# A change to a kernel

A Trainium2 kernel in Tile. Each change is traced through the code before it is run; then its result is given, and at the end why.

## The inputs

From the reference program:

~~~python
kernel_name = 'mk_gnn_preln_d1_gnn_r8_06bf6d'
_drawn_inputs = setup_inputs
def setup_inputs(seed: int=0):
    np.random.seed(seed)
    _w = jnp.asarray
    def _rec_inputs():
        import jax
        import jax.numpy as jnp
        _gk = jax.random.key(seed)
        x = -0.0003713 + 1 * jax.random.normal(jax.random.fold_in(_gk, 1), (12500, 256), jnp.float32)
        _s = jax.random.randint(jax.random.fold_in(_gk, 2), (100000,), 0, 12500, jnp.int32)
        _d = jax.random.randint(jax.random.fold_in(_gk, 3), (100000,), 0, 12500, jnp.int32)
        _loop = jnp.arange(12500, dtype=jnp.int32)
        src = jnp.concatenate([_s, _d, _loop])
        dst = jnp.concatenate([_d, _s, _loop])
        _o = jnp.argsort(dst, stable=True)
        src = src[_o]
        dst = dst[_o]
        edge_type_8 = jax.random.randint(jax.random.fold_in(_gk, 12), (212500,), 0, 8, jnp.int32)
        return (x, src, dst, edge_type_8)
    x, src, dst, edge_type_8 = _rec_inputs()
    def _L0_gnn_setup():
        import jax, jax.numpy as jnp
        import numpy as np
        N_NODES = 6250
        N_EDGES = 100000
        IN_FEAT = 256
        OUT_FEAT = 256
        NUM_RELS = 8
        ALPHA = 0.5
        key = jax.random.key(seed)
        k1, k2, k3, k4, k5, k6 = jax.random.split(key, 6)
        x = jax.random.normal(k1, (N_NODES, IN_FEAT), dtype=jnp.float32)
        edge_index = jax.random.randint(k2, (2, N_EDGES), 0, N_NODES, dtype=jnp.int64)
        edge_type = jax.random.randint(k3, (N_EDGES,), 0, NUM_RELS, dtype=jnp.int64)
        gain = float(np.sqrt(2.0))
        lim_w = gain * float(np.sqrt(6.0 / (IN_FEAT + OUT_FEAT)))
        weight = jax.random.uniform(k4, (NUM_RELS, IN_FEAT, OUT_FEAT), dtype=jnp.float32, minval=-lim_w, maxval=lim_w)
        loop_weight = jax.random.uniform(k5, (IN_FEAT, OUT_FEAT), dtype=jnp.float32, minval=-lim_w, maxval=lim_w)
        h_bias = jnp.zeros((OUT_FEAT,), dtype=jnp.float32)
        return {'edge_index': edge_index, 'x': x, 'edge_type': edge_type, 'weight': weight, 'h_bias': h_bias, 'loop_weight': loop_weight}
    _L0_gnn_all = _L0_gnn_setup()
    _L0_gnn_in = {k: v for k, v in _L0_gnn_all.items() if k in ('weight', 'h_bias', 'loop_weight')}
    del _L0_gnn_all
    return {'x': x, 'src': src, 'dst': dst, 'edge_type_8': edge_type_8, 'L0_gnn_weight': _L0_gnn_in['weight'], 'L0_gnn_h_bias': _L0_gnn_in['h_bias'], 'L0_gnn_loop_weight': _L0_gnn_in['loop_weight']}
def setup_inputs(seed=0):
    import zlib
    import numpy as np
    out = dict(_drawn_inputs(seed))
    spreads = {'L0_gnn_h_bias': (0.0, 0.31)}
    factors = {}
    for name, (base, spread) in spreads.items():
        noise = np.random.default_rng([zlib.crc32(name.encode()), seed]).standard_normal(out[name].shape)
        drawn = base * np.exp(spread * noise) if base else spread * noise
        out[name] = jnp.asarray(drawn.astype(out[name].dtype))
    for name, factor in factors.items():
        out[name] = (out[name] * factor).astype(out[name].dtype)
    return out
~~~

## The kernel

This version passes the check below. Parts that the changes do not touch are left out, as marked.

~~~python
import dataclasses
from contextlib import ExitStack
import concourse.bass as bass
import concourse.tile as tile
from concourse import mybir
from concourse.masks import make_identity, make_lower_triangular
from concourse._compat import with_exitstack
F32 = mybir.dt.float32
BF16 = mybir.dt.bfloat16
U8 = mybir.dt.uint8
I32 = mybir.dt.int32
AF = mybir.ActivationFunctionType
ALU = mybir.AluOpType
AX = mybir.AxisListType
PSUM = bass.MemoryType.PSUM
DRAM = bass.MemoryType.DRAM
SYNC_DEP = mybir.DependencyInfo(mybir.DependencyClass.Sync, mybir.DependencyReason.DATA)
DVE = mybir.EngineType.DVE
SP = mybir.EngineType.SP
ACT = mybir.EngineType.Activation
P = 128
EPS = 1e-5
ALPHA = 0.5
# ... lines 24 to 30 stand in the diff
SHIFT = 6
LASTS = 22
PLACES = 32
TURNS = 256
NEAR = 8
WIN = 22
TAPER = 2
REACH = ((0, 13), (5, 17))
GROUP = 128
SLOTS = 6
CLEARED = 3
RING = GROUP * SLOTS
MSGS = 66
AHEAD = 64
STARTED = 24
STEEP = 2
NARROW = 170
SLOPE = 5
NEXT = 24
CLOSE = 8
SINGLE = 26
FETCH = 4
SOURCES = 32
# ... lines 54 to 60 stand in the diff
LEAD = 4
PAIR = 2
LAG = 1
BANKS = 4
DELAY = 6
REST = 3
SOON = 8
BATCH = 4
SHARED = 3
# ... lines 70 to 79 stand in the diff
OVERDUE = 24
REGS = 16
class Plan:
    def __init__(self, N, E):
        U = PAIR * P
        first = RAW * U
        self.NU = NU = -(-E // U) if E <= first else RAW + -(-(E - first) // EDGES)
        self.EU = E - (NU - 1) * U if E <= first else E - first - (NU - RAW - 1) * EDGES
        self.NB = NB = 1 + -(-max(0, NU - RAW) // P)
        self.NT = NU * PAIR - (1 if self.EU <= P else 0)
        self.rate = N / E * EDGES
        s = 6.5 * (E / 4) ** 0.5 + EDGES
        lines = [(U, 0), (EDGES, first - RAW * EDGES)]
        last = (1.05 * EDGES, 1.05 * (first - RAW * EDGES) - 0.05 * E - 0.8 * EDGES + s)
        self.low = [(a * N / E, (b - s) * N / E) for a, b in [*lines, last]]
# ... lines 95 to 99 left out
        self.NG = len(self.starts)
        self.last = [
            min([NU - 1, *(int((e + 2 - b) / a) + 1 for a, b in self.low)]) for e in self.ends]
        self.last[-1] = NU - 1
# ... lines 104 to 106 left out
        self.blocks = [
            [k for k in range(1, NB)
             if max(a * (RAW + P * (k - 1)) + b for a, b in self.low) <= e + NEAR
             and max(a * min(NU - 1, RAW + P * k - 1) + b for a, b in self.high) + WIN + LASTS + 2 >= s]
            for s, e in zip(self.starts[::XG], self.starts[XG::XG] + [N])]
        self.typed = min([q for q, b in enumerate(self.blocks) if b], default=len(self.blocks))
        assert XG * self.typed >= SLOTS
def general_path(tc, x, src, dst, etype, bias, out, h32, w, wl, ident):
    nc = tc.nc
    N, D = x.shape
    E = src.shape[0]
    KC = D // P
    R = w.shape[2] // D
    with tc.tile_pool(name="gd", bufs=1, space=DRAM) as gd, \
            tc.tile_pool(name="gc", bufs=1) as gc, \
            tc.tile_pool(name="gs", bufs=1) as gs, \
            tc.tile_pool(name="gp", bufs=1, space=PSUM) as gp:
        hx = gd.tile([N * R, D], F32, name="hx")
        acc = gd.tile([N + P, D], F32, name="gacc")
        before = gc.tile([P, P], F32, name="before")
        make_lower_triangular(nc, before, val=1.0, diag=False)
# ... lines 128 to 131 left out
        nc.sync.dma_start(
            bias_bc, bass.AP(tensor=bias.tensor, offset=bias.offset, ap=[[0, P], [1, D]]))
        def at(a, start, n):
            return a[start : start + n] if isinstance(start, int) else a[bass.ds(start, n)]
        def nodes(d0, n):
            hr = gs.tile([P, D], F32, name="g_hr")
            nc.sync.dma_start(hr[:n], at(h32, d0, n))
            xr = gs.tile([P, D], F32, name="g_xr")
            nc.sync.dma_start(xr[:n], at(x, d0, n))
            pt = gp.tile([P, KC, P], F32, name="g_pt")
            for c in range(KC):
                nc.tensor.transpose(pt[:, c, :n], hr[:n, c * P : (c + 1) * P], ident[:n, :n])
            ht = gs.tile([P, KC, P], F32, name="g_ht")
            nc.vector.tensor_copy(ht[:, :, :n], pt[:, :, :n])
            ph = gp.tile([P, D], F32, name="g_ph")
            for c in range(KC):
                nc.tensor.matmul(ph[:n], ht[:, c, :n], wl[:, c, :], start=(c == 0), stop=(c == KC - 1))
            nc.vector.tensor_add(xr[:n], xr[:n], ph[:n])
            nc.vector.tensor_add(xr[:n], xr[:n], bias_bc[:n])
            nc.sync.dma_start(at(acc, d0, n), xr[:n])
            hs = gs.tile([P, R, D], F32, name="g_hs")
            for r in range(R):
                pr = gp.tile([P, D], F32, name="g_pr")
                for c in range(KC):
                    nc.tensor.matmul(
                        pr[:n], ht[:, c, :n], w[:, c, r * D : (r + 1) * D],
                        start=(c == 0), stop=(c == KC - 1))
                nc.vector.tensor_copy(hs[:n, r, :], pr[:n])
            nc.sync.dma_start(
                at(hx.rearrange("(n r) d -> n r d", r=R), d0, n), hs[:n])
        def edges(e0, n):
            column = [[1, n], [1, 1]]
            c = {}
            for name, a in (("s", src), ("d", dst), ("t", etype)):
                i = gs.tile([P, 1], I32, name=f"g_{name}")
                nc.sync.dma_start(i[:n], at(a, e0, n).rearrange("(p q) -> p q", q=1))
# ... lines 168 to 183 left out
            of = gs.tile([P, 1], I32, name="g_of")
# ... lines 185 to 187 left out
            nc.gpsimd.indirect_dma_start(
                out=m[:n], out_offset=None, in_=hx[:, :],
                in_offset=bass.IndirectOffsetOnAxis(ap=of[:n, 0:1], axis=0))
# ... lines 191 to 205 left out
def kernel_body(
    ctx: ExitStack,
    tc: tile.TileContext,
    x: bass.AP,
    src: bass.AP,
    dst: bass.AP,
    etype: bass.AP,
    weight: bass.AP,
    bias: bass.AP,
    loop_weight: bass.AP,
    out: bass.AP,
):
    nc = tc.nc
    N, D = x.shape
    E = src.shape[0]
    R = weight.shape[0]
    KC = D // P
# ... lines 223 to 225 left out
    assert KC * R * WIN <= 512
    plan = Plan(N, E)
    NT = plan.NT
    U = PAIR * P
    NU = plan.NU
# ... lines 231 to 234 left out
    assert RAW <= P and RAW % REGS == 0 and WIDE - U < 1 << SB and SPAN < N and P % TURN == 0 and BEFORE + EDGES < WIDE
# ... lines 236 to 240 left out
    const = ctx.enter_context(tc.tile_pool(name="const", bufs=1))
    ident = const.tile([P, P], F32, name="ident")
    eps = const.tile([P, 1], F32, name="eps")
    ones = const.tile([P, 1], F32, name="ones")
    w = const.tile([P, KC, R * D], F32, name="w")
    wl = const.tile([P, KC, D], F32, name="wl")
    low = const.tile([P, NB], F32, name="low")
    high = const.tile([P, NB], F32, name="high")
    counts = const.tile([P, NB], F32, name="counts")
    line = const.tile([P, XG * GROUP], F32, name="line")
    ones_b = const.tile([P, P], BF16, name="ones_b")
    zero = const.tile([P, 1], F32, name="zero")
    unused = const.tile([P, D], F32, name="unused")
    steps = const.tile([P, 1], F32, name="steps")
    most = const.tile([P, 1], F32, name="most")
    limit = const.tile([P, 1], F32, name="limit")
    taper = const.tile([P, 2 * PAIR], F32, name="taper")
    flag = const.tile([1, 1], I32, name="flag")
    NK = -(-(N + plan.skew) // RING)
    wraps = const.tile([P, NK], F32, name="wraps")
    def row_of(u):
        return (0, u) if u < RAW else (1 + (u - RAW) // P, (u - RAW) % P)
    NARROWED = max(0, (row_of(NU - 1)[1] + 1 - TAPER) // PAIR * PAIR)
# ... lines 264 to 266 left out
    def place_of(t):
        u, i = divmod(t, PAIR)
        half = 0 if PAIR * u + 1 == NT else PAIR - 1 - i
        b, row = row_of(u)
        return b, half, row
    with ExitStack() as main:
        ring = main.enter_context(tc.tile_pool(name="ringp", bufs=1))
        acc = ring.tile([P, KC, R, RING + 2 * WIN], F32, name="acc")
        ep = main.enter_context(tc.tile_pool(name="ep", bufs=1))
        rowp = main.enter_context(tc.tile_pool(name="rowp", bufs=ROWS))
        idx = main.enter_context(tc.tile_pool(name="idx", bufs=2))
        cols = main.enter_context(tc.tile_pool(name="cols", bufs=2))
        small = main.enter_context(tc.tile_pool(name="small", bufs=4))
        msgs = main.enter_context(tc.tile_pool(name="msgs", bufs=MSGS // PAIR))
        ohs = main.enter_context(tc.tile_pool(name="ohs", bufs=2 + LEAD // QUAD))
        early = main.enter_context(tc.tile_pool(name="early", bufs=1))
        marks = main.enter_context(tc.tile_pool(name="marks", bufs=1))
        selves = main.enter_context(tc.tile_pool(name="selves", bufs=SLOTS + 1))
        types = main.enter_context(tc.tile_pool(name="types", bufs=2))
        ps_e = main.enter_context(tc.tile_pool(name="ps_e", bufs=1, space=PSUM))
        banks = [ps_e.tile([P, 512], F32, name=f"ps{i}") for i in range(BANKS)]
        ps_c = main.enter_context(tc.tile_pool(name="ps_c", bufs=1, space=PSUM))
        fixed = ps_c.tile([P, 512], F32, name="fixed")
        iota_f = fixed[:, :C]
        packed = fixed[:, C : C + WIDE].bitcast(I32)
        assert C + WIDE <= 512
        ps_d = main.enter_context(tc.tile_pool(name="ps_d", bufs=1, space=PSUM))
        pt = ps_d.tile([P, 512], F32, name="pt")
        ps_o = main.enter_context(tc.tile_pool(name="ps_o", bufs=1, space=PSUM))
# ... lines 296 to 302 stand in the diff
        landings = [tc.alloc_semaphore(f"landed{i}") for i in range(LANDINGS)]
        landed = {}
        state = {"h32": None}
        runs = {}
        def in_run(kind, i, last):
            name, count = runs.get(kind, (None, 0))
            key = f"{kind}{count}"
            if last:
                if name is not None:
                    tc.declare_fence(i.ins, group=key)
                runs[kind] = (None, count + 1)
            else:
                tc.no_tile_sem_insts.add(i.ins.name)
                tc.add_to_no_dep_group(key, i.ins)
                runs[kind] = (key, count)
            return i
        def load_indices(b):
            nat = {name: ep.tile([P, WIDE + 1], I32, name=f"nat_{name}") for name in "std"}
            if b == 0:
                for name, a in (("s", src), ("d", dst), ("t", etype)):
                    nc.sync.dma_start(nat[name][:, :U], bass.AP(
                        tensor=a.tensor, offset=a.offset, ap=[[U, P], [1, U]]))
                return nat
            rows_ = min(P, NU - RAW - (b - 1) * P)
            first = RAW * U + (b - 1) * P * EDGES
            begins = [first + r * EDGES - BEFORE for r in range(rows_)]
            full = sum(e + WIDE + 1 <= E for e in begins)
            spans = [first + k * SPAN for k in range(-(-rows_ // TURN))]
            nat["spans"] = small.tile([P, 2], I32, name="spans")
# ... lines 332 to 336 left out
            for name, a, more in (("s", src, 0), ("d", dst, 1), ("t", etype, 0)):
                if full:
                    nc.sync.dma_start(nat[name][:full, : WIDE + more], bass.AP(
                        tensor=a.tensor, offset=a.offset + begins[0],
                        ap=[[EDGES, full], [1, WIDE + more]]))
                for r in range(full, rows_):
# ... lines 343 to 347 left out
            for k, e in enumerate(spans):
                n = min(TURN, rows_ - k * TURN)
                both = 2 if e + SPAN < E else 1
                queue.dma_start(nat["spans"][k * TURN : k * TURN + n, :both], bass.AP(
                    tensor=dst.tensor, offset=dst.offset + e, ap=[[0, n], [SPAN, both]]))
            return nat
        def turned(got, cols, to):
            def turn():
                for i in range(PAIR):
                    half = slice(i * P, (i + 1) * P)
                    in_run("turns", nc.tensor.transpose(
                        pt[:, half], got[cols][:, half], ident), i == PAIR - 1)
            return [lambda: shared(
                turn, [(2, lambda: nc.vector.tensor_copy(to(), pt[:, :U]))], wait=SETTLE)]
        def work_tile(got, name, tag, dtype=F32):
            got[name] = ep.tile(
                [P, U if tag == 3 else WIDE], dtype, tag=f"work{tag}", name=name)
# ... lines 365 to 367 left out
        def kept_sources(b, got):
            def keep():
                single[b] = idx.tile([P, P], I32, name="single")
# ... lines 371 to 373 left out
        def compacted(got, bit, bits, n):
            def step(k):
                m = work_tile(got, "moves", 5, I32)[:, :n]
# ... lines 377 to 381 left out
        def sources(b, got):
            if b == 0:
                def copy():
                    nc.vector.tensor_copy(work_tile(got, "sf", 2)[:, :U], got["s"][:, :U])
                return [copy, *turned(
                    got, "sf", lambda: gidx.setdefault(b, idx.tile([P, U], I32, name="gidx")))]
# ... lines 388 to 390 left out
            def spans():
                got["from_"] = small.tile([P, 1], F32, name="from_")
                nc.vector.tensor_tensor(got["from_"], got["spans"][:, 0:1], steps, op=ALU.add)
# ... lines 394 to 396 left out
                nc.vector.tensor_scalar(
                    got["kept"], got["kept"], most, limit if b == NB - 1 else float(U),
                    op0=ALU.add, op1=ALU.min)
# ... lines 400 to 408 left out
            def codes():
                nc.vector.scalar_tensor_tensor(
                    got["code"], got["code"], float(R), got["t"][:, :WIDE], op0=ALU.mult, op1=ALU.add)
            def packs():
                nc.vector.scalar_tensor_tensor(
                    packed, got["s"][:, :WIDE], float(1 << (TB + SB)), got["code"],
                    op0=ALU.mult, op1=ALU.add)
            def unpacks():
                nc.vector.tensor_single_scalar(
                    work_tile(got, "from", 5, I32)[:, :U], packed[:, :U], TB + SB,
                    op=ALU.logical_shift_right)
                nc.vector.tensor_scalar(
                    work_tile(got, "sf", 2)[:, :U], got["from"][:, :U], 0.0, float(N - 1),
                    op0=ALU.max, op1=ALU.min)
                nc.vector.tensor_single_scalar(
                    work_tile(got, "rest", 3, I32)[:, :U], packed[:, :U], (1 << (TB + SB)) - 1,
                    op=ALU.bitwise_and)
            return [rises, spans, stays, shifts, codes, packs, *compacted(got, TB, SB, WIDE), unpacks,
                    *turned(got, "sf", lambda: gidx.setdefault(b, idx.tile([P, U], I32, name="gidx"))),
                    *kept_sources(b, got)]
        def last_edges(b, got):
# ... lines 430 to 443 left out
            def codes():
                nc.vector.scalar_tensor_tensor(
                    core(got, "rise"), core(got, "rise"), -2.0 * R, core(got, "t"),
                    op0=ALU.mult, op1=ALU.add)
            def packs():
                nc.vector.scalar_tensor_tensor(
                    packed[:, :EDGES], core(got, "rise"), 1.0, got["end"][:, :EDGES],
                    op0=ALU.add, op1=ALU.mult)
            def number():
                got["ends"] = small.tile([P, 1], F32, name="number")
                nc.vector.tensor_reduce(got["ends"], got["end"][:, :EDGES], AX.X, ALU.add)
                stops[b] = small.tile([P, 1], F32, name="ends")
                nc.vector.tensor_tensor(stops[b], firsts[b], got["ends"], op=ALU.add)
            def kept():
                nc.vector.tensor_single_scalar(
                    work_tile(got, "kinds", 5, I32)[:, :LASTS], packed[:, :LASTS], 2 * R - 1,
                    op=ALU.bitwise_and)
                loops[b] = small.tile([P, 2, PLACES + LASTS], BF16, name="loops")
                nc.vector.memset(loops[b][:, 0, LASTS:PLACES], 0.0)
                nc.vector.scalar_tensor_tensor(
                    loops[b][:, 0, :LASTS], line[:, :LASTS], got["ends"], got["kinds"][:, :LASTS],
                    op0=ALU.is_lt, op1=ALU.mult)
            def begins():
                at = small.tile([P, LASTS], I32, name="at")
                nc.vector.tensor_scalar(
                    at, line[:, :LASTS], firsts[b], float(plan.skew), op0=ALU.add, op1=ALU.add)
                nc.vector.tensor_single_scalar(at, at, TURNS - 1, op=ALU.bitwise_and)
# ... lines 471 to 476 stand in the diff
            halves = [(slice(i * P, (i + 1) * P), o, n)
                      for i, (o, n) in enumerate(REACH if b < NB - 1 or b else ((0, WIN), (0, WIN)))]
            tapered = b == NB - 1 and b > 0
            def bases():
                if b == 0:
                    got["first"] = got["d"][:, 0:1]
                else:
                    up = small.tile([P, 1], I32, name="up")
                    nc.vector.tensor_single_scalar(
                        up, got["rest"][:, 0:1], TB, op=ALU.logical_shift_right)
                    got["first"] = small.tile([P, 1], F32, name="first")
                    nc.vector.tensor_tensor(got["first"], up, got["from_"], op=ALU.add)
# ... lines 489 to 492 left out
            def plain():
                nc.vector.tensor_scalar(
                    work_tile(got, "col", 2)[:, :U], got["d"][:, :U], got["base"], None,
# ... lines 496 to 506 left out
            def plain_typed():
                nc.vector.scalar_tensor_tensor(
                    got["col"][:, :U], got["col"][:, :U], float(R), got["t"][:, :U],
                    op0=ALU.mult, op1=ALU.add)
            def plain_final():
                for h, o, _ in halves:
                    nc.vector.scalar_tensor_tensor(
                        got["col"][:, h], got["col"][:, h], float(1 - R * o), got["there"][:, h],
                        op0=ALU.add, op1=ALU.mult)
            def plain_sum():
                nc.vector.memset(counts[:, b : b + 1], 0.0)
                nc.vector.tensor_reduce(
                    counts[:RAW, b : b + 1], got["there"][:RAW, :U], AX.X, ALU.add)
            def offs():
                off = small.tile([P, 1], F32, name="off")
                nc.vector.tensor_tensor(off, got["from_"], got["base"], op=ALU.subtract)
                got["add"] = small.tile([P, PAIR], F32, name="add")
                for i, (_, o, _) in enumerate(halves):
                    nc.vector.tensor_scalar(
                        got["add"][:, i : i + 1], off, float(R),
                        taper[:, i : i + 1] if tapered else float(1 - R * o),
                        op0=ALU.mult, op1=ALU.add)
            def fits():
                fit = got["fit"] = small.tile([P, 1], F32, name="fit")
                nc.vector.tensor_reduce(fit, core(got, "stay"), AX.X, ALU.add)
                nc.vector.tensor_scalar(
                    fit, fit, got["ends"], float(EDGES), op0=ALU.add, op1=ALU.is_equal)
# ... lines 534 to 539 left out
                for i, least, greatest in (
                        (0, 0, WIN), (1, -NEAR, WIN), (2, 0, WIDE - U), (3, 0, WIDE - U)):
# ... lines 542 to 545 left out
            def there():
                nc.vector.tensor_scalar(
                    work_tile(got, "there", 1)[:, :U], line[:, :U], got["kept"], None, op0=ALU.is_lt)
            def moved():
                work_tile(got, "col", 2)
                for i, (h, _, _) in enumerate(halves):
                    nc.vector.tensor_scalar(
                        got["col"][:, h], got["rest"][:, h], got["add"][:, i : i + 1], 0.0,
                        op0=ALU.add, op1=ALU.max)
            def to():
                for i, (h, _, n) in enumerate(halves):
                    nc.vector.scalar_tensor_tensor(
                        got["there"][:, h], got["col"][:, h],
                        taper[:, PAIR + i : PAIR + i + 1] if tapered else float(n * R),
                        got["there"][:, h],
                        op0=ALU.is_le, op1=ALU.mult)
            def final():
                nc.vector.tensor_tensor(
                    got["col"][:, :U], got["col"][:, :U], got["there"][:, :U], op=ALU.mult)
# ... lines 565 to 615 left out
        def shared(first, then, ready=lambda: True, wait=0):
# ... lines 617 to 621 left out
            jobs.append((first, list(then), ready, done["tile"] + wait, done["step"]))
        def advance(t):
            if active:
                at, f, _ = active[0]
# ... lines 626 to 662 left out
        def moments(rows_, n, then, begun=None):
            if not bunch:
                bunch.append(small.tile([P, 2 * BATCH, 6], F32, name="stats") if begun is None else begun)
# ... lines 666 to 669 left out
            for row in rows_:
# ... lines 671 to 673 left out
                bunch.append(([row], n, None))
            bunch.append(([], n, then))
        def moments_by_scalar(stats, rows_, first):
            n = len(rows_)
            slots = stats[:, first : first + n, :]
            nc.vector.memset(slots, 0.0)
            for k, row in enumerate(rows_):
                nc.scalar.activation(
                    unused, row, AF.Identity, scale=1.0 / D, accum_out=slots[:, k, 1:2])
            for k, row in enumerate(rows_):
# ... lines 684 to 687 left out
        def close():
# ... lines 689 to 692 left out
            rows_ = [(row, n) for r, n, _ in parts for row in r]
            k = len(rows_)
            halves = stats[:, :k, :].rearrange("p k (h c) -> p k h c", h=2)
            both = small.tile([P, 2 * BATCH, 3], F32, name="both")
            nc.vector.tensor_tensor(both[:, :k, :], halves[:, :, 0, :], halves[:, :, 1, :], op=ALU.add)
# ... lines 698 to 702 left out
            nc.vector.tensor_tensor(spread[:, :k], spread[:, :k], both[:, :k, 2], op=ALU.add)
# ... lines 704 to 706 left out
            def after():
# ... lines 708 to 710 left out
                for j, (row, n) in enumerate(rows_):
                    nc.scalar.activation(
                        row, row, AF.Relu, bias=shift[:n, j : j + 1], scale=rstd[:n, j : j + 1])
                for _, _, then in parts:
                    if then is not None:
# ... lines 716 to 718 left out
        def load_rows(i):
            if i < len(pieces):
                _, k, n = pieces[i]
                j = i % STAGED - ROWS
                if j < 0:
                    xts[i] = rowp.tile([P, XG, D], F32, tag="rows", name="xt")
                else:
                    xts[i] = w.rearrange("p c (a k d) -> p (c a) k d", k=XG, d=D)[:, j, :, :]
                nc.sync.dma_start(xts[i][:n, :k, :], rows_of(x, i))
        def norm_rows(i):
            d, k, n = pieces[i]
            xt = xts.pop(i)
# ... lines 731 to 735 left out
        def room(t):
            both = msgs.tile([P, PAIR, D], F32, name="msg")
            for i in range(PAIR):
                msg[t + i] = both[:, i, :]
        def single_rows(t):
            return (t % SINGLE == SINGLE - 1 and t + 2 * NEAR < NT
                    and state["h32"] is not None and t // QUAD * QUAD >= state["h32"] + LATE + AHEAD)
        def begin_fetch(t):
            if t not in msg:
                room(t - t % PAIR)
            fetched[t] = len(fetched)
            for k, r in enumerate(range(0, P, SOURCES)):
                engine = SP if k in BY_SP else ACT
                fetches[engine].append((
                    done["tile"] + HOLD,
                    lambda r=r, engine=engine: load_sources(t, r, engine)))
        def gather(t):
            if t % PAIR == 0 and t not in msg:
                room(t)
            if t % QUAD:
                kind[t] = kind[t - 1]
            else:
                kind[t] = "h" if state["h32"] is not None and t >= state["h32"] + LATE else "x"
            table = {"h": h32, "x": x}[kind[t]]
            b, i, u = place_of(t)
            if single_rows(t) and t not in fetched and t - done["tile"] >= FAR:
                begin_fetch(t)
# ... lines 763 to 771 stand in the diff
                tc.no_tile_sem_insts.add(i.ins.name)
                tc.add_to_no_dep_group(f"landed{t}", i.ins)
            if "unit" in latest:
                tc.add_manual_dep(
                    i.ins, latest["unit"], SYNC_DEP, reason="no faster than the sums")
        def goal(t):
            lead = max(NEXT, AHEAD - max(0, t - NARROW) // SLOPE)
            lead = min(lead, max(CLOSE, (NT - t) // SLOPE))
            return min(t + lead + 1, STARTED + STEEP * (t // PAIR * PAIR))
        def load_sources(t, r0, engine):
            b, _, u = place_of(t)
            _, vals = nc.values_load_multi_w_load_instructions(
                single[b][u : u + 1, r0 : r0 + SOURCES], engines=[engine],
                min_val=0, max_val=(N - 1) * D * 4,
                skip_runtime_bounds_check_because="clamped to the table where they are computed")
            queue = {SP: nc.sync, ACT: nc.scalar}[engine]
            k = fetched[t]
            def fetch_row(i, v):
                j = queue.dma_start(
                    msg[t][r0 + i : r0 + i + 1, :].bitcast(U8), h32_bytes[:, bass.ds(v, D * 4)])
                j.then_inc(counters[k % COUNTERS], 16)
                tc.no_tile_sem_insts.add(j.ins.name)
                tc.add_to_no_dep_group(f"rows{t}", j.ins)
                if i == 0 and k >= COUNTERS:
                    tc.add_manual_dep(
                        j.ins, summed[k - COUNTERS], SYNC_DEP, reason="counter is at rest")
            for i, v in reversed(list(enumerate(vals))):
                fetches[engine].insert(0, (0, lambda i=i, v=v: fetch_row(i, v)))
        def fetch(n):
            for list_ in fetches.values():
                for _ in range(n):
                    if list_ and list_[0][0] <= done["tile"]:
                        list_.pop(0)[1]()
        def onehots(t):
            n = min(QUAD, NT - t)
            o = ohs.tile([P, QUAD // PAIR, PAIR, C], F32, tag="oh", name="oh")
# ... lines 808 to 810 left out
            for v, i in ((n // PAIR, PAIR), (1, n % PAIR)):
                if v and i:
                    of = col[b].rearrange("p (i u) -> p u i", i=PAIR)[:, u + k : u + k + v, :i]
                    j = nc.vector.tensor_tensor(
                        o[:, k : k + v, :i, :width],
                        iota_f[:, :width].unsqueeze(1).unsqueeze(1).to_broadcast([P, v, i, width]),
                        of.unsqueeze(3).to_broadcast([P, v, i, width]), op=ALU.is_equal)
                    k += v
            for i in range(n):
                oh[t + i] = o[:, i // PAIR, place_of(t + i)[1], :]
                made[t + i] = j.ins.name
        def load_offsets(u0):
            n = min(REGS, NU - u0)
            b, q = row_of(u0)
            _, vals = nc.values_load_multi_w_load_instructions(
                place[b][0:1, q : q + n], engines=[DVE], min_val=0, max_val=RING - 1,
                skip_runtime_bounds_check_because="clamped to the ring where it is computed")
            for i, v in enumerate(vals):
                offsets[u0 + i] = v
        def edge_sums(t):
            m, o = msg.pop(t), oh.pop(t)
            if t % PAIR == 0:
                bank = banks[t // PAIR % BANKS]
                sums["ps"] = bank[:, : KC * R * WIN].rearrange("p (c k) -> p c k", c=KC)
            ps = sums["ps"]
            i = t % PAIR
            b, half, _ = place_of(t)
            first, width = (R * n for n in reach_of(t))
            end = t == NT - 1 or i == PAIR - 1
            free = added.get(t // PAIR - BANKS)
            if i == 0 and free is not None and latest["pe"] is not None:
                tc.add_manual_dep(latest["pe"], free.name, SYNC_DEP, reason="bank is free")
            if i == 0 and latest["pe"] is not None:
                tc.add_manual_dep(latest["pe"], made[t], SYNC_DEP, reason="one-hots are made")
            if t in fetched:
                k = fetched[t]
                j = nc.tensor.wait_ge(counters[k % COUNTERS], 16 * P * (k // COUNTERS + 1))
                tc.declare_fence(j.ins, group=f"rows{t}")
            for c in range(KC):
                j = nc.tensor.matmul(
                    ps[:, c, first : first + width], m[:, c * P : (c + 1) * P], o[:, :width],
                    start=(i == 0 and c == 0), stop=(end and c == KC - 1), skip_group_check=True)
                if t in landed and c == 0:
                    n = landed[t]
                    j.wait_op(landings[n % LANDINGS], 16 * (n // LANDINGS + 1), "sem-ge")
                    tc.declare_no_dep(
                        j.ins, group=f"landed{t}", reason="waits for the landing by count")
                    tc.declare_fence(j.ins, group=f"landed{t}")
                else:
                    in_run("sums", j, end and c == KC - 1)
            latest["pe"] = j.ins
            if end:
                latest["unit"] = j.ins.name
            if t in fetched:
                summed[fetched[t]] = j.ins.name
            return ps
        sums = {}
        latest, made = {"pe": None}, {}
        order = RING + WIN
        def add_sums(u, ps):
            empty = []
            for g in range(1, plan.NG):
                if plan.first[g] == u:
                    while plan.first[g] and (g, "slot") not in zeroed:
                        advance(None)
                    empty += [zeroed.pop(k) for k in [k for k in zeroed if k[0] == g]]
            a = acc[:, :, :, bass.ds(offsets.pop(u), WIN)]
            a = dataclasses.replace(a, dep_tracking_offset=order)
            ps = ps.rearrange("p c (d r) -> p c r d", r=R)
            i = nc.vector.tensor_tensor(a, a, ps, op=ALU.add)
            added[u] = i.ins
            for j in empty:
                tc.add_manual_dep(i.ins, j.name, SYNC_DEP, reason="columns are empty")
        def slot(g):
            return (plan.starts[g] + plan.skew) % RING, plan.ends[g] - plan.starts[g]
        def clear(g):
            s0, n = slot(g)
            a = acc[:, :, :, s0 : s0 + n].rearrange("p c r d -> p (c r) d")
            i = nc.scalar.activation(a, zero.unsqueeze(2).to_broadcast([P, KC * R, n]), AF.Copy)
            zeroed[g, "slot"] = i.ins
        def turn_nodes(g, pool):
            n = plan.ends[g] - plan.starts[g]
            pst = pt[:, : KC * P].rearrange("p (c d) -> p c d", c=KC)
            def turn():
                rows_ = got["h", g // XG][:, g % XG, :]
                for c in range(KC):
                    in_run("turns", nc.tensor.transpose(
                        pst[:, c, :n], rows_[:n, c * P : (c + 1) * P], ident[:n, :n]), c == KC - 1)
            def keep():
                got["self", g] = pool.tile([P, KC, GROUP], F32, name="self_t")
                nc.vector.tensor_copy(got["self", g][:, :, :n], pst[:, :, :n])
            return turn, keep, pst
        def begin(g):
            s0, n = slot(g)
            q = g // XG
            o = plan.starts[g] - plan.starts[XG * q]
            turn, keep, pst = turn_nodes(g, selves)
            def own(r):
                of = typed[q][:, o : o + n].unsqueeze(1).to_broadcast([P, KC, n])
                i = nc.vector.scalar_tensor_tensor(
                    acc[:, :, r, s0 : s0 + n], of, float(r + 1), pst[:, :, :n],
                    op0=ALU.is_equal, op1=ALU.mult)
                in_run("own", i, r == R - 1)
                if r == R - 1:
                    zeroed[g, "slot"] = i.ins
            def write():
                for r in range(R):
# ... lines 918 to 924 stand in the diff
                m = marks.tile([P, 2, XG * GROUP], BF16, tag=f"mark{k}", name="mark")
                for i, edge in enumerate((firsts[b], stops[b])):
                    in_run("marks", nc.vector.tensor_scalar(
                        m[:, i, :], line, edge, float(-plan.starts[XG * q]),
                        op0=ALU.subtract, op1=ALU.is_ge), b == plan.blocks[q][-1] and i == 1)
                marked[q].append((b, m))
        def find_types(q):
            def find():
                parts = [(b, m, i) for b, m in marked.pop(q) for i in range(2)]
                for b, m, i in parts:
                    in_run("types", nc.tensor.matmul(
                        pt[: PLACES + LASTS], loops[b][:, i, :], m[:, i, :],
                        start=(b, m, i) == parts[0], stop=(b, m, i) == parts[-1]),
                        (b, m, i) == parts[-1])
            def kinds_of():
                of = marks.tile([P, 2, XG * GROUP], BF16, tag="mark0", name="of")
                nc.vector.tensor_tensor(
                    of[:LASTS, 0, :].rearrange("p (h n) -> p h n", n=TURNS),
                    pt[PLACES : PLACES + LASTS, :].rearrange("p (h n) -> p h n", n=TURNS),
                    line[PLACES : PLACES + LASTS, :TURNS].unsqueeze(1).to_broadcast(
                        [LASTS, XG * GROUP // TURNS, TURNS]), op=ALU.is_equal)
                nc.vector.tensor_tensor(
                    of[:LASTS, 1, :], of[:LASTS, 0, :], pt[:LASTS, :], op=ALU.mult)
                marked[q] = of[:LASTS, 1, :]
            shared(find, [(2, kinds_of)])
            def spread():
                nc.tensor.matmul(pt, ones_b[:LASTS], marked.pop(q), start=True, stop=True)
            def types_of():
                typed[q] = types.tile([P, XG * GROUP], BF16, name="types")
# ... lines 954 to 956 left out
        def shorts(q):
            return int(plan.ends[XG * q] - plan.starts[XG * q] < P)
        def load_groups(name, table, q):
            if XG * q >= plan.NG:
                return
            groups = list(range(XG * q, min(plan.NG, XG * (q + 1))))
            rows_ = got[name, q] = rowp.tile([P, XG, D], F32, tag="rows", name=f"{name}r")
            short = shorts(q)
            for g in groups[:short]:
                n = plan.ends[g] - plan.starts[g]
                nc.sync.dma_start(rows_[:n, g % XG, :], table[plan.starts[g] : plan.ends[g]])
            if groups[short:]:
                nc.sync.dma_start(
                    rows_[:, short : len(groups), :],
                    table[plan.starts[groups[short]] : plan.ends[groups[-1]]].rearrange(
                        "(k p) d -> p k d", p=P))
        def group_ahead(g):
            q, k = divmod(g, XG)
# ... lines 975 to 978 left out
            work = []
            if g == 0:
                work.append((0.0, lambda: load(0)))
            if q < plan.typed:
                def turned_nodes():
                    turn, keep, _ = turn_nodes(g, early)
                    shared(turn, [(2, keep)])
                work.append((0.4, turned_nodes))
            if k == XG - 2:
                work.append((0.0, lambda: load(q + 1)))
            return work
        def wrap(g):
            i = nc.vector.tensor_add(
# ... lines 992 to 997 stand in the diff
            first_dep = [True]
            final = plan.NG - 1 if plan.NG > SLOTS + 1 else None
            def biased(g):
                q, k = divmod(g, XG)
                n = plan.ends[g] - plan.starts[g]
                rows_ = got["x", q]
                nc.vector.tensor_add(rows_[:n, k, :], rows_[:n, k, :], outs[g % 2][:n, 1, :])
# ... lines 1005 to 1010 stand in the diff
                        advance(None)
                    lhs, rhs = got["self", g][:, c, :n], wl[:, c, :]
                else:
                    lhs, rhs = acc[:, c, r, s0 : s0 + n], w[:, c, r * D : (r + 1) * D]
                i = nc.tensor.matmul(got["out", g][:n], lhs, rhs, start=(r == R and c == 0),
                                     stop=(r == R - 1 and c == KC - 1))
                latest["pe"] = in_run(
                    "loops" if r == R else "products", i, r >= R - 1 and c == KC - 1).ins
                if (r, c) == (R, 0) and g < 2:
                    tc.add_manual_dep(i.ins, done["bias"], SYNC_DEP, reason="one engine at a time")
                if r < R and first_dep[0]:
# ... lines 1022 to 1033 stand in the diff
                    to, of = out[first : d0 + n].rearrange("(k p) d -> p k d", p=P), rows_[:, shorts(q) :, :]
                    stores.append((done["tile"] + STORE, lambda: nc.sync.dma_start(to, of)))
                b = g + SLOTS
                q, k = divmod(b, XG)
                if b < plan.NG:
                    if q < plan.typed:
                        clear(b)
# ... lines 1041 to 1047 stand in the diff
                    if k == XG - 1:
                        find_types(q + 1)
            def last():
                done["late"].append((done["tile"] + REST, finish))
            work = []
            for r in [R, *range(R)] if g != final else range(R):
                for c in range(KC):
# ... lines 1055 to 1066 stand in the diff
            make_identity(nc, ident)
            iota_i = marks.tile([P, XG * GROUP], I32, tag="mark0", name="iota_i")
            nc.gpsimd.iota(iota_i, pattern=[[1, XG * GROUP]], base=0, channel_multiplier=0)
            tid = small.tile([P, NB], I32, name="tid")
            nc.gpsimd.iota(tid[:, 0:1], pattern=[[0, 1]], base=0, channel_multiplier=1)
            nc.gpsimd.iota(tid[:, 1:], pattern=[[P, NB - 1]], base=RAW, channel_multiplier=1)
            for k in range(NK):
                nc.gpsimd.memset(wraps[:, k : k + 1], (k + 1) * RING - plan.skew - 0.5)
            nc.vector.memset(eps, EPS)
            nc.vector.memset(ones, 1.0)
# ... lines 1077 to 1085 stand in the diff
                whole = small.tile([P, NB], I32, name="whole")
                f = small.tile([P, NB], F32, name="bound_f")
                nc.vector.tensor_scalar(f, tid, *lines[0], op0=ALU.mult, op1=ALU.add)
                for a, b in lines[1:]:
                    other = small.tile([P, NB], F32, name="bound_o")
                    nc.vector.tensor_scalar(other, tid, a, b, op0=ALU.mult, op1=ALU.add)
                    nc.vector.tensor_max(f, f, other)
                nc.vector.tensor_scalar(
                    whole, f, 0.0, float(max(0, N - WIN)), op0=ALU.max, op1=ALU.min)
                nc.vector.tensor_copy(bound, whole)
            after = []
# ... lines 1097 to 1099 left out
            turn = small.tile([P, 1], I32, name="turn")
            nc.vector.tensor_single_scalar(turn, tid[:, 0:1], TURN - 1, op=ALU.bitwise_and)
            for column, a, b in ((steps, EDGES - U, -BEFORE), (most, -U, SPAN)):
                nc.vector.tensor_scalar(
                    column, turn, float(a), float(b), op0=ALU.mult, op1=ALU.add)
            nc.vector.tensor_scalar(
                limit, tid[:, 0:1], float(row_of(NU - 1)[1]), float(-P if NT % PAIR else 0),
                op0=ALU.is_equal, op1=ALU.mult)
            nc.vector.tensor_scalar(limit, limit, float(U), None, op0=ALU.add)
# ... lines 1109 to 1111 left out
            for i, (o, n) in enumerate(REACH):
                for k, a, b in ((i, o, 1 - R * o), (PAIR + i, WIN - n, R * n)):
                    nc.vector.tensor_scalar(
                        taper[:, k : k + 1], wide, float(a), float(b), op0=ALU.mult, op1=ALU.add)
            nc.vector.tensor_copy(line, iota_i)
            nc.vector.tensor_copy(iota_f, line[:, 1 : C + 1])
            after.pop(0)()
# ... lines 1119 to 1123 left out
            after.pop(0)()
# ... lines 1125 to 1127 left out
            for g in range(min(CLEARED, plan.NG)):
                clear(g)
            background += [(4 * (g - CLEARED), lambda g=g: clear(g))
                           for g in range(CLEARED, min(SLOTS, plan.NG))]
            def load_weights():
                bias_in = got["bias"] = rowp.tile([P, XG, D], F32, tag="rows", name="biasr")[:, 0, :]
                nc.sync.dma_start(
                    bias_in, bass.AP(tensor=bias.tensor, offset=bias.offset, ap=[[0, P], [1, D]]))
                for c in range(KC):
# ... lines 1137 to 1140 left out
            def scale_weights():
                for o in outs:
                    i = nc.vector.tensor_copy(o[:, 1, :], got["bias"])
                done["bias"] = i.ins.name
                for c in range(KC):
# ... lines 1146 to 1148 left out
            def norms_end(t):
                state["h32"] = t + AHEAD
                load_weights()
                background.append((t + 6, scale_weights))
                background.sort(key=lambda a: a[0])
            def blocks_ahead(t):
                for b in range(1, NB):
                    if t == max(0, PAIR * (RAW + P * (b - 1)) - PREP):
                        for k, f in enumerate(prepare(b) if b > 1 else ahead):
                            if b > 1 or k:
                                background.append((t + ((LOADED if b > 1 else EARLY) + k if k else 0), f))
# ... lines 1160 to 1163 left out
            def batch(t, n=BATCH):
                done["scaled"] = t + n
                ts = raw(t, n)
                if ts:
                    moments([msg[i] for i in ts], P, None, begun.pop(t, None))
# ... lines 1169 to 1186 left out
            late = done["late"]
# ... lines 1188 to 1196 left out
            for t in range(NT):
# ... lines 1198 to 1257 left out
                if t % PAIR == PAIR - 1 or t == NT - 1:
                    waiting.append((t // PAIR, ps))
                while waiting and (len(waiting) > LAG or t >= NT - SOON * PAIR):
                    u, ps = waiting.pop(0)
                    add_sums(u, ps)
                    while (next_group < plan.NG and plan.last[next_group] <= u
# ... lines 1264 to 1276 left out
                        work = [] if g else group_ahead(0)
# ... lines 1278 to 1302 left out
def kernel(**inputs):
# ... lines 1304 to 1310 left out
    for name in _INS:
        a = _np.ascontiguousarray(inputs[name])
        arrays[f"in_{name}_dram"] = a
        args.append(nc.dram_tensor(f"in_{name}_dram", a.shape, _mybir.dt.from_np(a.dtype), kind="ExternalInput").ap())
    shape = tuple(inputs["x"].shape)
    args.append(nc.dram_tensor("out_0_dram", shape, _mybir.dt.float32, kind="ExternalOutput").ap())
# ... lines 1317 to 1320 left out
~~~

## The check

Each version is built for the chip and then run in the instruction-level simulator with its race detector on. The run must end, and the outputs must be finite and agree with the reference within bounds. A version can fail by a data race, a semaphore race, a deadlock, NaN or inf, wrong values, a read of memory that it has not written, or a refusal by the build. The simulator fills memory that was never written with NaN and refuses most reads of bytes that still belong to an earlier tile. Tile gives a tile its slot at its first write; tiles of one tag take their slots in the order in which the code first writes them, while other ready work may be reordered; a deadlock over slots is found when the kernel is built.

## Change 1, to the kernel above

~~~diff
--- before.py
+++ after.py
@@ -24,7 +24,7 @@
 XG = 4
 EDGES = 271
 TURN = 16
-RAW = 112
+RAW = 80
 SPAN = TURN * EDGES
 BEFORE = 6
 WIDE = 312
@@ -54,7 +54,7 @@
 BY_SP = (0, 2)
 HOLD = 8
 FAR = 40
-STORE = 24
+STORE = 44
 COUNTERS = 4
 LANDINGS = 68
 QUAD = 4
@@ -70,10 +70,10 @@
 ROWS = 6
 STAGED = 10
 FIRST = 4
-LATE = 8
+LATE = -4
 PREP = 232
 LOADED = 20
-EARLY = 44
+EARLY = 30
 SETTLE = 4
 ROOM = 5
 SHARE = 1.15
@@ -296,7 +296,7 @@
         outs = [ps_o.tile([P, 2, D], F32, name=f"po{i}") for i in range(2)]
         msg, oh, offsets, kind = {}, {}, {}, {}
         firsts, stops, loops, marked, typed, gidx, col = {}, {}, {}, {}, {}, {}, {}
-        added, zeroed = {}, {}
+        added, zeroed, listed, finished = {}, {}, set(), set()
         single, fetches, stores = {}, {SP: [], ACT: []}, []
         counters = [tc.alloc_semaphore(f"rows{i}") for i in range(COUNTERS)]
         fetched, summed = {}, {}
@@ -471,6 +471,7 @@
                 nc.vector.tensor_copy(loops[b][:, 0, PLACES:], at)
                 nc.vector.tensor_scalar(
                     loops[b][:, 1, :], loops[b][:, 0, :], -1.0, None, op0=ALU.mult)
+                listed.add(b)
             return [selves_, ends, moves, codes, packs, number,
                     *compacted(got, TB + 1, (EDGES - 1).bit_length(), EDGES), kept, begins]
         def columns(b, got):
@@ -763,9 +764,10 @@
             if t in fetched:
                 return
             at = i * P + u
+            of = direct[:, i : i + 1] if t < PAIR else gidx[b][:, at : at + 1]
             i = nc.gpsimd.indirect_dma_start(
                 out=msg[t], out_offset=None, in_=table[:, :],
-                in_offset=bass.IndirectOffsetOnAxis(ap=gidx[b][:, at : at + 1], axis=0))
+                in_offset=bass.IndirectOffsetOnAxis(ap=of, axis=0))
             if kind[t] == "h":
                 n = landed[t] = len(landed)
                 i.then_inc(landings[n % LANDINGS], 16)
@@ -918,7 +920,7 @@
                     writes.append((g, 0.42, lambda r=r: own(r)))
             shared(turn, [(2, write), (2, keep)], lambda: q in typed)
         def mark(q):
-            while any(b not in loops for b in plan.blocks[q]):
+            while any(b not in listed for b in plan.blocks[q]):
                 step()
             marked[q] = []
             for k, b in enumerate(plan.blocks[q]):
@@ -992,6 +994,8 @@
                 acc[:, :, :, 0:WIN], acc[:, :, :, 0:WIN], acc[:, :, :, RING : RING + WIN])
             tc.add_manual_dep(i.ins, added[plan.last[g]].name, SYNC_DEP, reason="sums complete")
             nc.vector.memset(acc[:, :, :, RING : RING + WIN], 0.0)
+        def behind(i):
+            tc.add_manual_dep(i.ins, latest["unit"], SYNC_DEP, reason="behind the last edges")
         def group_work(g):
             d0 = plan.starts[g]
             s0, n = slot(g)
@@ -1005,6 +1009,8 @@
             def product(r, c, g=g):
                 n = plan.ends[g] - plan.starts[g]
                 if (r, c) == (R, 0):
+                    while g == final and final - 2 not in finished:
+                        late.pop(0)[1]()
                     got["out", g] = outs[g % 2][:, 0, :]
                 if r == R:
                     while ("self", g) not in got:
@@ -1022,12 +1028,16 @@
                     first_dep[0] = False
                     tc.add_manual_dep(i.ins, added[plan.last[g]].name, SYNC_DEP, reason="sums complete")
             def finish():
+                finished.add(g)
                 q, k = divmod(g, XG)
                 rows_ = got["x", q]
                 if g != final:
                     biased(g)
                 nc.vector.tensor_add(rows_[:n, k, :], rows_[:n, k, :], got["out", g][:n])
-                if XG * (q + 2) >= plan.NG or n < P:
+                if final is not None and g in (final - 2, final - 1):
+                    alone = rows_[:n, k, :]
+                    stores.append((NT, lambda: behind(nc.sync.dma_start(out[d0 : d0 + n], alone))))
+                elif XG * (q + 2) >= plan.NG or n < P:
                     nc.sync.dma_start(out[d0 : d0 + n], rows_[:n, k, :])
                 elif k == XG - 1:
                     first = plan.starts[XG * q + shorts(q)]
@@ -1041,7 +1051,7 @@
                     else:
                         begin(b)
                 if q + 1 >= plan.typed and XG * (q + 1) < plan.NG:
-                    if k == XG // 4:
+                    if k == max(XG // 4, SLOTS - XG * q):
                         load_groups("h", h32, q + 1)
                     if k == XG - 2:
                         mark(q + 1)
@@ -1055,12 +1065,14 @@
                     work.append((0.55, lambda r=r, c=c: product(r, c)))
             work.append((0.0, last))
             if final is not None and g == final - 1:
+                work = [(0.55, lambda c=c: product(R, c, final)) for c in range(KC)] + work
                 work.append((0.0, lambda: biased(final)))
-                for c in range(KC):
-                    work.append((0.55, lambda c=c: product(R, c, final)))
             return work
         with tc.manual_schedule():
             load = prepare(0)
+            direct = const.tile([P, PAIR], I32, name="direct")
+            with nc.allow_non_contiguous_dma(reason="one unit's indices, a column a tile"):
+                nc.scalar.dma_start(direct, src[:U].rearrange("(i p) -> p i", p=P))
             load[0]()
             for i in range(STAGED):
                 load_rows(i)
@@ -1077,9 +1089,11 @@
             nc.vector.memset(ones_b, 1.0)
             nc.vector.memset(zero, 0.0)
             head = len(sources(0, {}))
+            for t in range(PAIR):
+                gather(t)
             for f in load[1 : 1 + head]:
                 f()
-            for t in range(min(STARTED, NT)):
+            for t in range(PAIR, min(STARTED, NT)):
                 gather(t)
             gathered = min(STARTED, NT)
             for bound, lines in ((low, plan.low), (high, plan.high)):
~~~

### Trace

1. The diff, in order.
 - RAW 112→80: unit layout, block rows, `counts[:RAW]`, group typing.
 - STORE 24→44: delayed output stores, `rows` slots.
 - LATE 8→-4: first tile gathered from `h32`. EARLY 44→30: start of block 1 preparation.
 - New sets `listed` and `finished`; `listed.add(b)` ends `begins`; `mark` waits on it.
 - `gather` takes offsets from `direct` for t<2. `direct` is a new [128,2] I32 tile in `const`, filled by a DMA on the scalar queue.
 - `behind` and the `final-2`/`final-1` stores at NT.
 - `product` drains `late` before the final group opens bank `po{final%2}`; final's loop products move ahead of group final-1's work.
 - The `h` load condition becomes `max(XG // 4, SLOTS - XG * q)`.
 - Gathers 0 and 1 move ahead of the index conversion.

2. RAW arithmetic, N=12500, E=212500. first=80*256=20480 and 192020/271 rounds up to 709, so NU=789 and NB=1+6=7. Before it was NU=791, NB=7, so widths of `low`, `high` and `counts` are unchanged. EU=192020-708*271=152, above 128, so NT=1578 (even). `place_of` then never takes its odd branch, and `limit` adds -P only if NT%PAIR, now 0. `assert RAW <= P and RAW % REGS == 0` holds with 80%16=0. `load_offsets` takes 16 units from u0: 80 and 80+128k are multiples of 16, so no load crosses a block. The tile boundary is 160, divisible by QUAD=4.

3. Last block. row_of(788)=(6,68-th of base 80+640=720), that is b=6, row 68, with 69 rows. Row 67 begins at 193920+67*271-6=212071 and ends at 212384, inside E; row 68 begins at 212342 and is the one partial row, as one row was partial before (row 38). Spans: 69 rows need 5, the last starting at 211264, where +4336 passes E, so `both` is 1. The old layout also ended with `both` = 1. NARROWED becomes 66. The partial-row filling is in left-out lines, with the same kind of input.

4. Group typing. Could fewer raw units leave a group untyped? s≈1769 edges, so low at unit 80 is about 15.06*80-104=1101 nodes. Groups q end near 468, 980, 1492, so `plan.typed`=2 (at RAW=112 the low was about 1583, giving 3). `assert XG * self.typed >= SLOTS` reads 8>=6. Finish of g=0 gives b=6, q=1, k=2. The old condition k==1 at q=1 would need b=5, which never occurs, so `h` for q=2 would be missed; the new one is max(1, 6-4)=2 and fires. At q=2 it is max(1,-2)=1 as before. b=6 and 7 are below typed and go to `clear`; b=8 at finish of g=2 goes to `begin`, after `mark(2)` at g=0 and `find_types(2)` at g=1. The order is complete.

5. `mark(2)` now comes very early. Can it read a half-made `loops[1]`? `loops[b]` is assigned in `kept`, while columns PLACES: and row 1 are written in `begins`. Waiting on `loops` could stop between the two; waiting on `listed` stops after the last write. `firsts[1]` is used by `number` and `stops[1]` written there, before `begins`. The body of `step` is left out; the loop form is unchanged.

6. `direct`. In block 0 the turned index gives gidx[p, i*128+u]=src[u*256+i*128+p]. For u=0 that is src[i*128+p]. `src[:U].rearrange("(i p) -> p i", p=P)` gives direct[p,i]=src[i*128+p]. t=0 has half i=1, t=1 half i=0, and `of` is computed with that `i` before `i` is rebound to the instruction. Values agree. The DMA is written before the gathers and is tracked by Tile, so the gather waits for it. It is I32, [P,1], as the old slice. The 4-byte runs are slow but declared non-contiguous. Growth is 8 bytes a partition plus padding.

7. Early gathers: `kind[0]` gets "x" since `h32` is None; tile 1 inherits it; `room(0)` makes both rows; `single_rows` is false; `latest` has no "unit". The second loop starts at 2 and makes room there. No tile is gathered twice.

8. STORE=44 and the 6 `rows` slots. Steady order is x(q), h(q+2), x(q+1), h(q+3), x(q+2), h(q+4), x(q+3). x(q+3) is wanted around g=4q+10, about 7 groups or some 110 tiles after finish of 4q+3; the store comes at 44. Early: x0,h0,h2,x1,h1, then h3 at finish(3) when h0 is dead, x2 makes x0,x1,h1,h2,h3,x2 = 6. h4 at finish(7) finds h1 and h2 turned. The slots suffice.

9. The final group. Its bank is that of final-2. Does the hoisted start=True product overwrite an unread sum? `while g == final and final - 2 not in finished: late.pop(0)[1]()` writes final-2's DVE adds into program order first; `last` of final-2 appended that finish before final-1's work begins, so the list is not empty. `late` is the same list as `done["late"]`. The WAR on the bank is then tracked. The Trainium skill's PSUM page says a first_mm matmul clears only its own bank; final-1 uses the other bank, so both open groups keep their bits. `biased(final)` reads the bias half between final's loop products and its later ones; DVE and PE share a bank there but Tile orders both sides, and what it reads is not the half that the open group writes.

10. In the hoist, (R,0) and (R,1) of final form one "loops" run closed at c==KC-1, then final-1 opens its own. `s0` of final-1 is not used for r==R. `n` is recomputed. The self tile is awaited by the existing loop.

11. Stores at NT: `alone`, `d0` and `n` are locals of their own calls. `behind` uses the name in `latest["unit"]`, whose matmul ends a run. done["tile"] stays below NT in the loop, so the emptying of `stores` lies in left-out lines; the printed lines show no loss.

12. LATE=-4. h32=t+64, so tiles from t+60 not yet gathered read `h32`. Tiles already gathered keep kind "x". Is the table written in program order by then? `norms_end` also reloads `w`, used for staged rows, which points to norms already issued; its call is left out. Landing counts: at most 66 messages live against 68 semaphores, so no count is shared.

13. Forecast: the riskiest new access is final's early start=True write to final-2's bank, closed by the `finished` loop. Leftover doubt is the unseen call of `norms_end` against the earlier `h32` reads and the unseen flush of `stores`. No printed line leads to a failure, so a pass is expected.

Verdict before the run: it passes the check (chance of passing: 72 in 100).

### Result

The version passed the check. It also gave the right result on a Trainium2 chip.

## Why change 1 passed

A near version read memory that it had not written, or went out of bounds:

~~~text
RuntimeError: Attempt to read data for sbuf tensor xr_37835 (id: 1885) accessed memory that's potentially conflicting with
  - xr_32026 (line 965, id: 1670)
~~~

From that version to this one:

~~~diff
--- before.py
+++ after.py
@@ -1036,6 +1036,6 @@
                 nc.vector.tensor_add(rows_[:n, k, :], rows_[:n, k, :], got["out", g][:n])
                 if final is not None and g in (final - 2, final - 1):
-                    stores.append((NT, lambda: behind(
-                        nc.sync.dma_start(out[d0 : d0 + n], rows_[:n, k, :]))))
+                    alone = rows_[:n, k, :]
+                    stores.append((NT, lambda: behind(nc.sync.dma_start(out[d0 : d0 + n], alone))))
                 elif XG * (q + 2) >= plan.NG or n < P:
                     nc.sync.dma_start(out[d0 : d0 + n], rows_[:n, k, :])
~~~

In `finish`, the deferred store for `final - 2` and `final - 1` is queued with time `NT` and runs later. After queueing it, the same call executes `q, k = divmod(b, XG)` with `b = g + SLOTS`. So `k` no longer names the group's row when the lambda runs. The line `alone = rows_[:n, k, :]` takes the slice before that rebinding. `d0` and `n` belong to `group_work` and are not rebound.

The near version sliced `rows_[:n, k, :]` inside the lambda. As SLOTS is 6 and XG is 4, each store then read row (g+6)%4, two away from its own. The `starts` lines are left out. If they give 98 groups of at most 128 nodes, `final` is 97. Group 95 would read row 1 instead of 3, and group 96 row 2 instead of 0. The last tile holds only groups 96 and 97, in rows 0 and 1, so its row 2 was never loaded and still belongs to an earlier tile of tag `rows`. The message fits: `xr_37835` was read where `xr_32026` conflicts. That this is group 96's store is likely, since the message names no instruction.

The rule is Python's late binding of closure variables, from the code, plus the checker's stale-byte rule in the message.

The trace in hindsight. The pass was forecast without the decisive line. Step 11 met it with "`alone`, `d0` and `n` are locals of their own calls", which is true. It did not ask why `alone` exists or notice that `k` is rebound in the same call. Step 13 named the `final` bank opening as riskiest, and step 9's closure of that by the `finished` loop holds. Step 11 (flush at NT, `done["tile"]`), step 12 (call of `norms_end`), step 8 (loading schedule) and step 4 (group ends) rested partly on left-out lines. The pass settles in the simulator the doubts on the flush and on the `h32` reads, and the chip result was right too.

To carry over. When a change defers an instruction in a lambda, check each name it reads for a later rebinding in the same call, here `k` in `finish`, and whether the slice was taken before it.
